# A change to a kernel

A Trainium2 kernel in Tile for eight cores. Each change is traced through the code before it is run; then its result is given, and at the end why.

## The inputs

From the reference program:

~~~python
kernel_name = 'mk_macaron_d1_jaxref_r8_d34b66'
~~~

The reference program's inputs, by name, type and shape, before any split over the cores:

~~~text
L0_attn_hidden_states: bfloat16 [1, 2048, 512]
L0_attn_Wq: bfloat16 [4096, 512]
L0_attn_Wk: bfloat16 [1024, 512]
L0_attn_Wv: bfloat16 [1024, 512]
L0_attn_Wo: bfloat16 [512, 4096]
L0_attn_Wg: bfloat16 [4096, 512]
L0_attn_Win: bfloat16 [32, 512]
L0_attn_dt_bias: bfloat16 [32]
L0_attn_A_log_bias: bfloat16 [32]
L0_attn_gnorm_w: bfloat16 [128]
L0_ffn_router_weight: bfloat16 [64, 512]
L0_ffn_router_bias: bfloat16 [64]
L0_ffn_expert_bias: bfloat16 [64, 512]
~~~

## The kernel

This version passes the check below.

~~~python
import numpy as np
import ml_dtypes
import concourse.bass as bass
import concourse.tile as tile
from concourse import mybir
BF = mybir.dt.bfloat16
F32 = mybir.dt.float32
ACT = mybir.ActivationFunctionType
ALU = mybir.AluOpType
PSUM = bass.MemoryType.PSUM
DRAM = bass.MemoryType.DRAM
GROUPS = [list(range(8))]
CORES = ("core_a", "core_b", "hbm")
P = 128
HID = 512
L = 2048
NCH = 16
NH = 4
def input_shard_spec():
    return {
        "L0_attn_Wq": (CORES, None),
        "L0_attn_Wk": (CORES, None),
        "L0_attn_Wv": (CORES, None),
        "L0_attn_Wg": (CORES, None),
        "L0_attn_Win": (CORES, None),
        "L0_attn_dt_bias": (CORES,),
        "L0_attn_A_log_bias": (CORES,),
        "L0_attn_Wo": (None, CORES),
    }
def _tables():
    inv = 1.0 / 10000.0 ** (np.arange(0, P, 2, dtype=np.float32) / P)
    ang = np.arange(L, dtype=np.float32)[None, :] * inv.astype(np.float32)[:, None]
    cos = np.concatenate([np.cos(ang), np.cos(ang)], 0)
    sin = np.concatenate([-np.sin(ang), np.sin(ang)], 0)
    idx = np.arange(P)
    b16 = lambda a: np.ascontiguousarray(a.astype(ml_dtypes.bfloat16))
    sel = np.zeros((P, 8, P), np.float32)
    for n in range(8):
        for s in range(8):
            for t in range(16):
                sel[s * 16 + t, n, n * 16 + t] = 1.0
    return dict(
        cs=b16(np.stack([cos, sin], 1)),
        ident=b16(np.eye(P)),
        ident32=np.eye(P, dtype=np.float32),
        ones=b16(np.full((P, P), 1.0 / P)),
        sel=b16(sel),
        tri=(idx[:, None] <= idx[None, :]).astype(np.float32),
        one32=np.ones((P, P), np.float32),
        mask=np.where(idx[None, :] >= idx[:, None], 0.0, -1e30).astype(np.float32),
    )
def kernel(tc: tile.TileContext, ins: dict, outs: list) -> None:
    from contextlib import ExitStack
    nc = tc.nc
    out = outs[0]
    x_d = ins["L0_attn_hidden_states"]
    with ExitStack() as es:
        const = es.enter_context(tc.tile_pool(name="const", bufs=1))
        big = es.enter_context(tc.tile_pool(name="big", bufs=1))
        work = es.enter_context(tc.tile_pool(name="work", bufs=2))
        small = es.enter_context(tc.tile_pool(name="small", bufs=4))
        psum = es.enter_context(tc.tile_pool(name="psum", bufs=1, space=PSUM))
        dram = es.enter_context(tc.tile_pool(name="dram", bufs=1, space=DRAM))
        def pst(tag, bufs, shape=(P, 512), dt=F32):
            return psum.tile(list(shape), dt, name="ps_" + tag, tag=tag, bufs=bufs)
        ET = mybir.EngineType
        es.enter_context(
            tc.manual_schedule(engines={ET.Activation, ET.PE, ET.DVE, ET.Pool, ET.SP})
        )
        nc.scalar.preload_act_table_set("natural_log_exp_and_others")
        pid = nc.sync.partition_id()
        xv = x_d.rearrange("o (a n r t) h -> (o r) a n t h", a=2, n=8, r=8, t=16)
        xb = []
        for a in range(2):
            t = big.tile([P, HID], BF, name=f"xb{a}", tag="vw", bufs=7)
            nc.sync.dma_start(
                out=t[:],
                in_=xv[bass.ds(pid, 1), a].rearrange("o n t h -> (o n) t h"),
            )
            xb.append(t)
        tab = _tables()
        def load_const(name, dt, q):
            arr = tab[name]
            d = nc.inline_tensor(arr, name=f"c_{name}")
            t = const.tile(list(arr.shape), dt, name=name)
            q.dma_start(out=t[:], in_=d[:])
            return t
        def load_in(name, shape, src, q=nc.sync):
            t = const.tile(shape, BF, name=name)
            q.dma_start(out=t[:], in_=src)
            return t
        def load_w(key, rows):
            nt = rows // P
            tag = {"Wq": "ktok", "Wg": "vtok", "Wo": "gate", "Wv": "vw", "Wk": "vw"}[key]
            t = big.tile([P, nt, HID], BF, name="raw_" + key, tag=tag, bufs={"gate": 4, "vw": 7}.get(tag, 1))
            nc.sync.dma_start(
                out=t[:], in_=ins["L0_attn_" + key].rearrange("(a p) h -> p a h", p=P)
            )
            return t
        ident = load_const("ident", BF, nc.gpsimd)
        rw = load_in("rw", [64, HID], ins["L0_ffn_router_weight"][:, :], nc.scalar)
        rbB = load_in("rbB", [P, 64], ins["L0_ffn_router_bias"][:].partition_broadcast(P))
        eb_raw = load_in("eb_raw", [64, HID], ins["L0_ffn_expert_bias"][:, :])
        eb = const.tile([64, HID], BF, name="eb")
        wv = load_w("Wv", 128)
        win = load_in("raw_Win", [NH, HID], ins["L0_attn_Win"][:, :])
        wk = load_w("Wk", 128)
        wq = load_w("Wq", 512)
        wg = load_w("Wg", 512)
        gw = load_in("gw", [P, 1], ins["L0_attn_gnorm_w"][:].unsqueeze(1))
        alog = load_in("alog", [P, NH], ins["L0_attn_A_log_bias"][:].partition_broadcast(P))
        dtb = load_in("dtb", [P, NH], ins["L0_attn_dt_bias"][:].partition_broadcast(P))
        wo = load_w("Wo", 512)
        tri = load_const("tri", F32, nc.gpsimd)
        one32 = load_const("one32", F32, nc.gpsimd)
        ident32 = load_const("ident32", F32, nc.gpsimd)
        ones = load_const("ones", BF, nc.gpsimd)
        mask = load_const("mask", F32, nc.gpsimd)
        nc.gpsimd.tensor_scalar(eb[:], eb_raw[:], 0.5, None, op0=ALU.mult)
        eps = const.tile([P, 1], F32, name="eps")
        nc.vector.memset(eps[:], 1e-5)
        sl = lambda i: slice(i * P, (i + 1) * P)
        rot = [0]
        def alt(shape=(P, 512), dt=F32):
            tags = [("y", 2), ("s", 1), ("c", 1), ("ss", 1), ("y", 2), ("o", 1)]
            t = tags[rot[0] % 6]
            rot[0] += 1
            return pst(t[0], t[1], shape, dt)
        rwT = const.tile([P, 4, 64], BF, name="rwT")
        rwT32 = const.tile([P, 4, 64], F32, name="rwT32")
        nws = const.tile([P, 64], F32, name="nws")
        id2 = const.tile([P, 64], BF, name="id2")
        neg1 = const.tile([P, P], BF, name="neg1")
        nc.vector.memset(neg1[:], -1.0)
        def w_r():
            pt = alt((P, 4, 64), BF)
            for kt in range(4):
                nc.tensor.transpose(pt[:, kt, :], rw[:, sl(kt)], ident[:64, :64])
            nc.scalar.copy(rwT[:], pt[:])
        def w_r2():
            pn = alt((P, 64))
            for kt in range(4):
                nc.tensor.matmul(
                    pn[:], neg1[:], rwT[:, kt, :], start=kt == 0, stop=kt == 3
                )
            nc.scalar.copy(nws[:], pn[:])
        def ln_stats(src, n=P):
            st = small.tile([P, 6], F32, name="st", tag="st")
            nc.vector.bn_stats(st[:n], src)
            mv = small.tile([P, 2], F32, name="mv", tag="mv")
            nc.vector.bn_aggr(mv[:n], st[:n])
            yield 0
            rs = small.tile([P, 1], F32, name="rs", tag="rs")
            nc.scalar.activation(rs[:n], mv[:n, 1:2], ACT.Ln, bias=eps[:n])
            nc.scalar.activation(rs[:n], rs[:n], ACT.Exp, scale=-0.5)
            return mv, rs
        def normed_T(src, mv, rs, dst, n=P):
            h = work.tile([P, HID], BF, name="h", tag="h")
            nc.vector.tensor_scalar(
                h[:n], src, mv[:n, 0:1], rs[:n], op0=ALU.subtract, op1=ALU.mult
            )
            yield 0
            p = pst("proj", 2, (P, 4, P), BF)
            for kt in range(4):
                nc.tensor.transpose(p[:, kt, :n], h[:n, sl(kt)], ident[:n, :n])
            nc.scalar.copy(
                dst.rearrange("p s k f -> p k s f"),
                p[:].rearrange("p k (s f) -> p k s f", s=2),
            )
        def ffn_steps(src, dst, n=P, ps=None, slow=False, pT=None, centre=False, xtag=None):
            lo = src.dtype == BF
            centre = centre or lo
            pj = ps or (lambda shape=(P, 512), dt=F32: pst("proj", 2, shape, dt))
            p = pT or (alt((P, 4, P), BF) if lo else pj((P, 4, P)))
            idt = ident if lo else ident32
            if pT is None:
                for kt in range(4):
                    nc.tensor.transpose(p[:, kt, :n], src[:, sl(kt)], idt[:n, :n])
            xT = work.tile([P, 4, P], BF if lo else F32, name="xT", tag="xT" if lo else "x2T", bufs=2 if lo else 1)
            nc.scalar.copy(xT[:, :, :n], p[:, :, :n])
            yield 0
            mv, rs = yield from ln_stats(src, n)
            if ps:
                ngm = small.tile([P, 1], F32, name="ngm", tag="ngm")
                nc.vector.tensor_scalar(ngm[:n], mv[:n, 0:1], -1.0, None, op0=ALU.mult)
                xc = work.tile([P, HID], F32, name="xc", tag="lt", bufs=1)
                nc.scalar.activation(xc[:n], src, ACT.Identity, bias=ngm[:n])
            elif centre and not lo:
                xc = work.tile([P, HID], F32, name="xc", tag="lt", bufs=1)
                nc.gpsimd.tensor_scalar(xc[:n], src, mv[:n, 0:1], None, op0=ALU.subtract)
            yield 0
            pl = (alt if lo else pj)((P, 64))
            wt = rwT if lo else rwT32
            for kt in range(4):
                nc.tensor.matmul(
                    pl[:n], xT[:, kt, :n], wt[:, kt, :], start=kt == 0, stop=kt == 3
                )
            yield 1
            lg = small.tile([P, 64], F32, name="lg", tag="lg", bufs=2)
            if lo:
                nc.vector.scalar_tensor_tensor(
                    lg[:n], nws[:n], mv[:n, 0:1], pl[:n], op0=ALU.mult, op1=ALU.add
                )
            nc.vector.scalar_tensor_tensor(
                lg[:n], lg[:n] if lo else pl[:n], rs[:n], rbB[:n], op0=ALU.mult, op1=ALU.add
            )
            m8 = small.tile([P, 8], F32, name="m8", tag="m8")
            nc.vector.max(m8[:n], lg[:n])
            nm = small.tile([P, 1], F32, name="nm", tag="nm")
            nc.vector.tensor_scalar(nm[:n], m8[:n, 0:1], -1.0, None, op0=ALU.mult)
            if slow:
                yield 0
            if lo:
                xc = work.tile([P, HID], F32, name="xc", tag=xtag, bufs=1)
                nc.vector.tensor_scalar(xc[:n], src, mv[:n, 0:1], None, op0=ALU.subtract)
            ex = small.tile([P, 64], F32, name="ex", tag="ex", bufs=2)
            z = small.tile([P, 1], F32, name="z", tag="z")
            nc.scalar.activation(ex[:n], lg[:n], ACT.Exp, bias=nm[:n], accum_out=z[:n])
            yield 1
            w = small.tile([P, 64], BF, name="w", tag="w")
            ws = small.tile([P, 1], F32, name="ws", tag="ws")
            nc.vector.scalar_tensor_tensor(
                w[:n], lg[:n], m8[:n, 7:8], ex[:n], op0=ALU.is_ge, op1=ALU.mult,
                accum_out=ws[:n],
            )
            if slow:
                yield 0
            pw = pj((64, P), BF)
            nc.tensor.transpose(pw[:, :n], w[:n], ident[:n, :n])
            s2 = small.tile([P, 1], F32, name="s2", tag="s2")
            nc.vector.reciprocal(s2[:n], z[:n])
            u = small.tile([P, 1], F32, name="u", tag="u")
            nc.vector.scalar_tensor_tensor(
                u[:n], ws[:n], s2[:n], rs[:n], op0=ALU.mult, op1=ALU.mult
            )
            yield 0
            wT = small.tile([64, P], BF, name="wT", tag="wT")
            nc.vector.tensor_copy(wT[:, :n], pw[:, :n])
            yield 0
            pm = pj()
            halves = (slice(0, 256), slice(256, HID)) if ps else (slice(0, HID),)
            for f in halves:
                nc.tensor.matmul(pm[:n, f], wT[:, :n], eb[:, f], start=True, stop=True)
            t = work.tile([P, HID], F32, name="t", tag="fft", bufs=2)
            if not (ps or centre):
                c = small.tile([P, 1], F32, name="c", tag="c")
                nc.vector.tensor_scalar(
                    c[:n], mv[:n, 0:1], u[:n], -0.5, op0=ALU.mult, op1=ALU.mult
                )
            nc.vector.tensor_scalar(u[:n], u[:n], 0.5, 1.0, op0=ALU.mult, op1=ALU.add)
            if not (ps or centre):
                nc.vector.tensor_scalar(
                    t[:n], src, u[:n], c[:n], op0=ALU.mult, op1=ALU.add
                )
            else:
                if ps:
                    yield 0
                f = halves[0]
                nc.vector.tensor_scalar(
                    t[:n, f], xc[:n, f], u[:n], mv[:n, 0:1], op0=ALU.mult, op1=ALU.add
                )
                for f in halves[1:]:
                    nc.scalar.activation(
                        t[:n, f], xc[:n, f], ACT.Identity, bias=mv[:n, 0:1], scale=u[:n]
                    )
            yield 1
            for f in halves:
                nc.vector.scalar_tensor_tensor(
                    dst[:, f], pm[:n, f], s2[:n], t[:n, f], op0=ALU.mult, op1=ALU.add
                )
        def exchange(cc, k, dst, src, pattern, repeat):
            kw = dict(repeat=pattern) if repeat else dict(rearrange=pattern)
            inc = cc.remote_dma_broadcast_einops(dst, src, remote_sem=cc.sems[k], **kw)
            cc.wait_inc(cc.sems[k], inc, acquire=[dst])
        evs = [big.tile([P, 2, 8, 4, 64], BF, name=f"ev{a}", tag=f"ev{a}") for a in range(2)]
        every = [big.tile([P, 4, 8, P], BF, name=f"hc{a}", tag=f"hc{a}") for a in range(2)]
        x1 = [big.tile([P, HID], F32, name=f"x1_{a}") for a in range(2)]
        cc1 = es.enter_context(ExitStack())
        ccg = cc1.enter_context(
            tc.collective(replica_groups=GROUPS, shared_outs=[e[:] for e in evs], sems=4)
        )
        def pre(a):
            t = x1[a]
            yield from ffn_steps(xb[a][:], t[:], xtag=("lt", "tmp")[a])
            mv, rs = yield from ln_stats(t[:])
            yield 1
            hn = work.tile([P, 2, 4, 64], BF, name="hn", tag="hn")
            yield from normed_T(t[:], mv, rs, hn[:])
            incs = [
                ccg.remote_dma_broadcast_einops(
                    evs[a][:, i],
                    hn[:, i],
                    remote_sem=ccg.sems[2 * a + i],
                    repeat="R p k f -> S p R k f",
                )
                for i in range(2)
            ]
            for i in range(2):
                ccg.wait_inc(ccg.sems[2 * a + i], incs[i], acquire=[evs[a][:, i]])
            yield 1
        def wT4(dst, srcs, scale=None):
            p = alt((P, 4, P), BF)
            for i, s in enumerate(srcs):
                nc.tensor.transpose(p[:, i, :], s, ident[:])
            if scale is None:
                nc.scalar.copy(dst, p[:])
            else:
                nc.scalar.activation(dst, p[:], ACT.Copy, scale=scale)
        wvT = const.tile([P, 4, 132], BF, name="wvT")
        wkT = const.tile([P, 4, P], BF, name="wkT")
        wgT = const.tile([P, NH, 4, P], BF, name="wgT")
        wqT = const.tile([P, NH, 4, P], BF, name="wqT")
        woT = const.tile([P, NH, HID], BF, name="woT")
        gw32 = const.tile([P, 1], F32, name="gw32")
        nA = const.tile([P, NH], F32, name="nA")
        def w_v():
            wT4(wvT[:, :, 0:P], [wv[:, 0, sl(k)] for k in range(4)])
            pw_ = alt((P, 4, NH), BF)
            for kt in range(4):
                nc.tensor.transpose(pw_[:, kt, :], win[:, sl(kt)], ident[:NH, :NH])
            nc.scalar.copy(wvT[:, :, P : P + NH], pw_[:])
        def w_k():
            wT4(wkT[:], [wk[:, 0, sl(k)] for k in range(4)])
        def w_g(h):
            wT4(wgT[:, h], [wg[:, h, sl(k)] for k in range(4)])
        def w_q(h):
            wT4(wqT[:, h], [wq[:, h, sl(k)] for k in range(4)])
        def w_o(h):
            wT4(
                woT[:, h, :].rearrange("p (a b) -> p a b", a=4),
                [wo[:, k, sl(h)] for k in range(4)],
                gw32[:],
            )
        def hcopy(a):
            for i in range(2):
                for kt in range(4):
                    nc.vector.tensor_copy(
                        every[a][:, kt, 4 * i : 4 * i + 4].rearrange(
                            "p n (r t) -> p n r t", r=8
                        ),
                        evs[a][:, i, :, kt, :].rearrange("p r (n t) -> p n r t", n=4),
                    )
        recv = [big.tile([P, 8, HID], BF, name=f"recv{a}") for a in range(2)]
        gate, qT, qe, vw, dec = {}, {}, {}, {}, {}
        ktok = big.tile([P, NCH, P], BF, name="ktok", tag="ktok")
        vtok = big.tile([P, NCH, P], BF, name="vtok", tag="vtok")
        bcol = big.tile([P, NCH, NH], F32, name="bcol")
        cdec = big.tile([P, NCH, NH], F32, name="cdec")
        wcol = big.tile([P, NCH, NH], F32, name="wcol")
        def grp(g, kt):
            return evs[g // 2][:, g % 2, :, kt, :].rearrange(
                "p r (n t) -> p n r t", n=4
            )
        zt = small.tile([P, NCH, NH], F32, name="zt", tag="zt", bufs=1)
        def v_dt(n2):
            p = alt((P, 2, 256))
            c0 = n2 * 2
            for j in range(2):
                for kt in range(4):
                    nc.tensor.matmul(
                        p[:, j, 0:132],
                        every[c0 // 8][:, kt, c0 % 8 + j, :],
                        wvT[:, kt, :],
                        start=kt == 0,
                        stop=kt == 3,
                    )
            nc.scalar.copy(vtok[:, c0 : c0 + 2, :], p[:, :, 0:P])
            nc.vector.tensor_tensor(
                zt[:, c0 : c0 + 2, :],
                p[:, :, P : P + NH],
                dtb[:].unsqueeze(1).broadcast_to([P, 2, NH]),
                op=ALU.add,
            )
        def dt_chain():
            W = NCH * NH
            s32 = lambda nm: small.tile([P, NCH, NH], F32, name=nm, tag=nm, bufs=1)
            fl = lambda t: t[:].rearrange("p a b -> p (a b)")
            na = s32("na")
            nc.vector.scalar_tensor_tensor(
                na[:], zt[:], -1.0, zt[:], op0=ALU.mult, op1=ALU.min
            )
            nc.scalar.activation(na[:], na[:], ACT.Exp)
            nc.scalar.activation(na[:], na[:], ACT.Ln, bias=1.0)
            dt = s32("dt")
            nc.vector.scalar_tensor_tensor(
                dt[:], zt[:], 0.0, na[:], op0=ALU.max, op1=ALU.add
            )
            g = s32("g")
            nc.vector.tensor_tensor(
                g[:], dt[:], nA[:].unsqueeze(1).broadcast_to([P, NCH, NH]), op=ALU.mult
            )
            nc.vector.tensor_scalar(dt[:], dt[:], 1e-18, None, op0=ALU.max)
            yield
            pg = alt((P, 2, W))
            nc.tensor.matmul(pg[:, 0, :], tri[:], fl(g), start=True, stop=True)
            nc.tensor.matmul(pg[:, 1, :], one32[:], fl(g), start=True, stop=True)
            Gc = s32("Gc")
            nc.vector.tensor_copy(fl(Gc), pg[:, 0, :])
            nc.scalar.activation(dt[:], dt[:], ACT.Ln)
            nc.scalar.activation(fl(cdec), pg[:, 1, :], ACT.Exp)
            yield
            pr = alt((W, P))
            nc.tensor.transpose(pr[:], fl(Gc), ident32[:])
            grow = small.tile([W, P], F32, name="grow", tag="grow", bufs=1)
            nc.vector.tensor_copy(grow[:], pr[:])
            erow = small.tile([W, P], BF, name="erow", tag="erow", bufs=1)
            nc.scalar.activation(erow[:], pr[:], ACT.Exp)
            nc.gpsimd.dma_start(out=gd[:], in_=grow[:])
            nc.gpsimd.dma_start(out=ed[:], in_=erow[:])
            nc.vector.tensor_tensor(bcol[:], dt[:], Gc[:], op=ALU.subtract)
            wl = s32("wl")
            nc.vector.tensor_tensor(fl(wl), pg[:, 1, :], fl(bcol), op=ALU.add)
            nc.scalar.activation(wcol[:], wl[:], ACT.Exp)
        gd = dram.tile([NCH * NH, P], F32, name="gd")
        ed = dram.tile([NCH * NH, P], BF, name="ed")
        def fetch(pair, which, store, q=nc.sync):
            if pair >= NCH // 2:
                return
            src = (gd, ed)[which]
            rs = slice(pair * 8, pair * 8 + 8)
            t = work.tile(
                [P, 8 * P], (F32, BF)[which], name=("Gb", "eGb")[which], tag=("Gb", "eGb")[which]
            )
            q.dma_start(
                out=t[:], in_=src[rs, :].rearrange("a b -> (a b)").partition_broadcast(P)
            )
            store[pair] = t[:].rearrange("p (n h i) -> p n h i", n=2, h=NH)
        def gate_mm(g, h, early=True):
            if g not in gate:
                gate[g] = big.tile([P, NH, 512], BF, name="gate", tag="gate", bufs=4)
            p = alt() if early else pst("proj", 2)
            for kt in range(4):
                nc.tensor.matmul(
                    p[:], wgT[:, h, kt, :], grp(g, kt), start=kt == 0, stop=kt == 3
                )
            sg = work.tile([P, 512], F32, name="sg", tag=("lt", "tmp")[h % 2], bufs=1)
            nc.scalar.activation(sg[:], p[:], ACT.Tanh, scale=0.5)
            return g, h, p, sg
        def gate_mul(g, h, p, sg):
            nc.vector.scalar_tensor_tensor(
                gate[g][:, h, :], sg[:], 1.0, p[:], op0=ALU.add, op1=ALU.mult
            )
        def gate_unit(g, h):
            gate_mul(*gate_mm(g, h))
        def qk_unit(g, h, early=False):
            if g not in qT:
                qT[g] = big.tile([P, NH + 1, 512], BF, name="qT", tag="qT", bufs=3)
            raw = work.tile([P, 512], BF, name="raw", tag="raw", bufs=4)
            sw = work.tile([P, 512], BF, name="sw", tag="sw", bufs=4)
            p = alt() if early else pst("proj", 2)
            for kt in range(4):
                w = wkT[:, kt, :] if h == 4 else wqT[:, h, kt, :]
                nc.tensor.matmul(p[:], w, grp(g, kt), start=kt == 0, stop=kt == 3)
            nc.scalar.copy(raw[:], p[:])
            nc.sync.dma_start(out=sw[0:64], in_=raw[64:128])
            nc.sync.dma_start(out=sw[64:128], in_=raw[0:64])
            return g, h, raw, sw
        def rope(unit):
            g, h, raw, sw = unit
            gs = slice(g * 512, (g + 1) * 512)
            nc.vector.tensor_tensor(raw[:], raw[:], cs_t[:, 0, gs], op=ALU.mult)
            nc.vector.tensor_tensor(sw[:], sw[:], cs_t[:, 1, gs], op=ALU.mult)
            nc.vector.tensor_tensor(qT[g][:, h, :], raw[:], sw[:], op=ALU.add)
        def k_transpose(g):
            p = pst("proj", 2, (P, 4, P), BF)
            for j in range(4):
                nc.tensor.transpose(p[:, j, :], qT[g][:, NH, sl(j)], ident[:])
            nc.vector.tensor_copy(ktok[:, g * 4 : g * 4 + 4, :], p[:])
        Gbs, eGbs, gms = {}, {}, {}
        def p_gm(c):
            if c >= NCH:
                return
            gm = work.tile([P, NH, P], F32, name="gm", tag="gm")
            nc.gpsimd.tensor_tensor(
                gm[:],
                Gbs[c // 2][:, c % 2],
                mask[:].unsqueeze(1).broadcast_to([P, NH, P]),
                op=ALU.add,
            )
            gms[c] = gm
        def a_dec(c):
            if c >= NCH:
                return
            gm = gms.pop(c)
            dec[c] = big.tile([P, NH, P], BF, name="dec", tag="dec", bufs=5)
            for h in range(NH):
                nc.scalar.activation(
                    dec[c][:, h, :], gm[:, h, :], ACT.Exp, bias=bcol[:, c, h : h + 1]
                )
        def p_vw(c):
            if c >= NCH - 1:
                return
            vw[c] = big.tile([P, NH, P], BF, name="vw", tag="vw", bufs=7)
            nc.gpsimd.tensor_tensor(
                vw[c][:],
                vtok[:, c, :].unsqueeze(1).broadcast_to([P, NH, P]),
                wcol[:, c, :].unsqueeze(2).broadcast_to([P, NH, P]),
                op=ALU.mult,
            )
        def p_qe(c):
            if c >= NCH:
                return
            if c > 0:
                qe[c] = big.tile([P, NH, P], BF, name="qe", tag="qe", bufs=3)
                (nc.gpsimd if c >= 13 else nc.vector).tensor_tensor(
                    qe[c][:],
                    qT[c // 4][:, 0:NH, sl(c % 4)],
                    eGbs[c // 2][:, c % 2],
                    op=ALU.mult,
                )
        state = {}
        def t_scores(c):
            if c >= NCH:
                return
            cs = sl(c % 4)
            qt = qT[c // 4]
            ps = pst("s", 1, (P, NH, P))
            nc.tensor.matmul(ps[:], qt[:, NH, cs], qt[:, 0:NH, cs], start=True, stop=True)
            state["s", c] = ps
        def v_sd(c):
            if c >= NCH:
                return
            sd = work.tile([P, NH, P], BF, name="sd", tag="sd")
            nc.vector.tensor_tensor(sd[:], state.pop(("s", c))[:], dec[c][:], op=ALU.mult)
            state["sd", c] = sd
        def t_y(c):
            py = pst("y", 2, (P, NH, P))
            nc.tensor.matmul(
                py[:], vtok[:, c, :], state.pop(("sd", c))[:], start=True, stop=c == 0
            )
            if c > 0:
                sb = state["S"]
                for h in range(NH):
                    nc.tensor.matmul(
                        py[:, h, :], sb[:, h, :], qe[c][:, h, :], start=False, stop=h == NH - 1
                    )
            state["py", c] = py
        def t_cs(c):
            if c >= NCH - 1:
                return
            pc = pst("c", 1, (P, NH, P))
            nc.tensor.matmul(pc[:], ktok[:, c, :], vw[c][:], start=True, stop=True)
            state["pc"] = pc
        def p_S(c):
            if c >= NCH - 1 or c == 0:
                return
            tmp = work.tile([P, NH, P], F32, name="tmp", tag="tmp", bufs=1)
            nc.gpsimd.tensor_tensor(
                tmp[:],
                state["S"][:],
                cdec[:, c, :].unsqueeze(2).broadcast_to([P, NH, P]),
                op=ALU.mult,
            )
            state["tmp"] = tmp
        def v_S(c):
            if c >= NCH - 1:
                return
            pc = state.pop("pc")
            sb = work.tile([P, NH, P], BF, name="sb", tag="sb")
            if c == 0:
                nc.vector.tensor_copy(sb[:], pc[:])
            else:
                nc.vector.tensor_tensor(sb[:], pc[:], state.pop("tmp")[:], op=ALU.add)
            state["S"] = sb
        def a_sq(c):
            sq = work.tile([P, NH, P], BF, name="sq", tag="sq")
            nc.scalar.activation(sq[:], state["py", c][:], ACT.Square)
            state["sq", c] = sq
        def v_yg(c):
            yg = work.tile([P, NH, P], BF, name="yg", tag="yg", bufs=3)
            nc.vector.tensor_tensor(
                yg[:], state.pop(("py", c))[:], gate[c // 4][:, :, sl(c % 4)], op=ALU.mult
            )
            state["yg", c] = yg
        def t_ss(c):
            pss = pst("ss", 1, (P, NH, P))
            nc.tensor.matmul(
                pss[:], ones[:], state.pop(("sq", c))[:], start=True, stop=True
            )
            state["ss", c] = pss
        def a_ln(c):
            lt = work.tile([P, NH, P], F32, name="lt", tag="lt", bufs=1)
            nc.scalar.activation(lt[:], state.pop(("ss", c))[:], ACT.Ln, bias=eps[:])
            state["lt", c] = lt
        def a_rr(c):
            lt = state.pop(("lt", c))
            rr = work.tile([P, NH, P], BF, name="rr", tag="rr")
            nc.scalar.activation(rr[:], lt[:], ACT.Exp, scale=-0.5)
            state["rr", c] = rr
        def v_yn(c):
            if c < 0:
                return
            yg = state["yg", c]
            nc.vector.tensor_tensor(yg[:], yg[:], state.pop(("rr", c))[:], op=ALU.mult)
        def t_o(c):
            if c < 0:
                return
            yg = state.pop(("yg", c))
            po = pst({NCH - 1: "c", NCH - 2: "s"}.get(c, "o"), 1)
            for h in range(NH):
                nc.tensor.matmul(
                    po[:], yg[:, h, :], woT[:, h, :], start=h == 0, stop=h == NH - 1
                )
            state["po", c] = po
        def a_ob(c):
            if c < 0:
                return
            if c % 2 == 0 and c < NCH - 2:
                state["o"] = work.tile([P, 2, HID], BF, name="ob", tag="ob")
            nc.scalar.copy(state["o"][:, c % 2, :], state.pop(("po", c))[:])
        def send(c, lone=False):
            if c < 0 or (c % 2 == 0 and not lone):
                return
            n = c % 8
            lo = n if lone else n - 1
            exchange(
                cc,
                c - 6 if lone else c // 2,
                recv[c // 8][:, lo : n + 1, :],
                state["o"][:, lo % 2 : n % 2 + 1, :],
                "R (S t) c f -> S (R t) c f",
                False,
            )
        ov = out.rearrange("o (a n r t) h -> (o a) n t r h", a=2, n=8, r=8, t=16)
        def finish_steps(a, n0, n1, res, k, ps=None, off=0, brk=(1, 3, 5, 7)):
            np_ = (n1 - n0) * 16
            pT = None
            if ps:
                pa = ps()
                nc.tensor.matmul(
                    pa[:np_], id2[:, off:], res, start=True, stop=False,
                    skip_group_check=True,
                )
                pT = ps((P, 4, P))
                for kt in range(4):
                    nc.tensor.matmul(
                        pT[:, kt, :np_],
                        res[:, sl(kt)],
                        id2[:, off:],
                        start=kt == 0,
                        stop=False,
                        skip_group_check=True,
                    )
                yield 0
            else:
                pa = pst("proj", 2)
            new = []
            for n in range(n0, n1):
                nc.tensor.matmul(
                    pa[:np_],
                    sel[:, n - n0, :np_],
                    recv[a][:, n, :],
                    start=n == n0 and not ps,
                    stop=n == n1 - 1,
                    skip_group_check=bool(ps),
                )
                new.append(n)
                if n not in brk:
                    continue
                if ps:
                    for m in new:
                        for kt in range(4):
                            nc.tensor.matmul(
                                pT[:, kt, :np_],
                                recv[a][:, m, sl(kt)],
                                sel[:, m - n0, :np_],
                                start=False,
                                stop=m == n1 - 1 and kt == 3,
                                skip_group_check=True,
                            )
                new = []
                yield 0
            if ps:
                x2 = pa
            else:
                x2 = work.tile([P, HID], F32, name="x2", tag="x2", bufs=2)
                nc.vector.tensor_tensor(x2[:np_], pa[:np_], res, op=ALU.add)
            yield 1
            ob = work.tile([P, HID], BF, name="fo", tag="fo", bufs=2)
            yield from ffn_steps(x2[:np_], ob[:np_], np_, ps, k == 0, pT, k == 1)
            yield 0
            for i, f in enumerate((slice(0, 256), slice(256, HID)) if ps else (slice(0, HID),)):
                exchange(
                    cc, 10 + k + i, fin[a][n0 * 16 : n1 * 16, :, f], ob[:np_, f],
                    "R p f -> S p R f", True,
                )
            yield 1
            for n in range(n0, n1):
                if (k == 0 and n in (2, 5)) or (k == 1 and n == 3):
                    yield 1
                q = (nc.sync, nc.scalar, nc.gpsimd)[0 if k == 2 or n < (2, 3)[k] else 2]
                q.dma_start(out=ov[a, n], in_=fin[a][n * 16 : (n + 1) * 16])
            yield 1
        pend = []
        def U(g, h):
            pend.append(qk_unit(g, h, True))
        def R():
            if pend:
                rope(pend.pop(0))
        gates = [(g, h) for g in range(4) for h in range(NH)]
        def ng(n=1):
            for _ in range(n):
                gate_unit(*gates.pop(0))
        def warm():
            p = pst("proj", 2)
            nc.tensor.matmul(
                p[:], ident[:], wqT[:, 0].rearrange("p a b -> p (a b)"), start=True, stop=True
            )
        G_ = dict(A=pre(0), B=pre(1))
        W_ = dict(r=w_r, n=w_r2, v=w_v, k=w_k)
        for w_ in """
            r A1 n A2 A3 A4 B1 B2 A5 B3 A6 v A7 A8 k q0 A9 Q1 B4 D D D D A10 E1 A11 A12 c B5
            q2 D D B6 B7 q3 B8 g0 g1 U4 B9 B10 g2 U0 B11 B12 h g3
        """.split():
            if w_[0] in "AB":
                next(G_[w_[0]], None)
            elif w_[0] == "q":
                w_q(int(w_[1]))
            elif w_[0] == "g":
                w_g(int(w_[1]))
            elif w_[0] == "D":
                warm()
            elif w_[0] == "U":
                U(0, int(w_[1]))
            elif w_ == "Q1":
                qp = alt((P, 4, P), BF)
                for i in range(4):
                    nc.tensor.transpose(qp[:, i, :], wq[:, 1, sl(i)], ident[:])
            elif w_ == "E1":
                nc.scalar.copy(wqT[:, 1], qp[:])
            elif w_ == "c":
                cs_t = load_const("cs", BF, nc.gpsimd)
            elif w_[0] == "h":
                hcopy(0)
            else:
                W_[w_]()
        nc.gpsimd.tensor_tensor(id2[:], ident[:, :64], ident[:, 64:], op=ALU.add)
        nc.gpsimd.tensor_scalar(nws[:], nws[:], 1.0 / HID, None, op0=ALU.mult)
        nc.gpsimd.tensor_tensor(
            rwT32[:], rwT[:], nws[:].unsqueeze(1).to_broadcast([P, 4, 64]), op=ALU.add
        )
        nc.vector.tensor_scalar(gw32[:], gw[:], 0.5, None, op0=ALU.mult)
        nc.scalar.activation(nA[:], alog[:], ACT.Exp)
        nc.vector.tensor_scalar(nA[:], nA[:], -1.0, None, op0=ALU.mult)
        cc1.close()
        for n2 in range(4):
            v_dt(n2)
        U(0, 1)
        U(0, 2)
        hcopy(1)
        R()
        for n2 in range(4, 8):
            v_dt(n2)
        sel = load_const("sel", BF, nc.sync)
        fin = [
            big.tile([P, 8, HID], BF, name=f"fin{a}", tag=f"hc{a}") for a in range(2)
        ]
        cc = es.enter_context(
            tc.collective(
                replica_groups=GROUPS,
                shared_outs=[t[:] for t in recv + fin],
                sems=14,
            )
        )
        va = dt_chain()
        next(va)
        U(0, 3)
        w_o(0)
        w_o(1)
        next(va)
        R()
        U(1, 4)
        list(va)
        w_o(2)
        w_o(3)
        R()
        U(1, 0)
        R()
        fetch(0, 0, Gbs, nc.gpsimd)
        fetch(0, 1, eGbs, nc.gpsimd)
        U(1, 1)
        R()
        U(1, 2)
        R()
        U(1, 3)
        R()
        nc.scalar.preload_act_table_set("exp_and_others")
        p_gm(0)
        p_gm(1)
        ng(1)
        ng(1)
        k_transpose(0)
        fetch(1, 0, Gbs)
        fetch(1, 1, eGbs)
        ng(1)
        R()
        ng(2)
        a_dec(0)
        ng(1)
        R()
        a_dec(1)
        ng(1)
        R()
        p_gm(2)
        p_qe(0)
        p_qe(1)
        p_gm(3)
        fetch(2, 0, Gbs)
        fetch(2, 1, eGbs)
        p_vw(0)
        p_vw(1)
        ng(1)
        R()
        k_transpose(1)
        U(2, 4)
        ng(1)
        a_dec(2)
        p_gm(4)
        p_vw(2)
        ng(2)
        a_dec(3)
        p_gm(5)
        p_vw(3)
        fetch(3, 0, Gbs)
        R()
        ng(2)
        a_dec(4)
        p_vw(4)
        p_vw(5)
        ng(3)
        t_scores(0)
        v_sd(0)
        nc.scalar.preload_act_table_set("natural_log_exp_and_others")
        U(2, 0)
        U(2, 1)
        units = [(2, 2), (2, 3)] + [(3, h) for h in (4, 0, 1, 2, 3)]
        fa = finish_steps(0, 0, 8, x1[0][:], 0)
        fa_at = {(8, 0): 1, (8, 1): 1, (9, 1): 1, (10, 0): 1, (10, 1): 1, (11, 0): 2,
                 (11, 1): 1, (12, 2): 1, (12, 0): 1, (12, 1): 1, (13, 0): 1, (13, 1): 1, (14, 0): 1,
                 }
        def fa_step(c, i):
            for _ in range(fa_at.get((c, i), 0)):
                next(fa)
        done_k = [2]
        def split_x1():
            xs = work.tile([P, 2, HID], BF, name="xs", tag="gm")
            nc.gpsimd.tensor_copy(xs[64:128, 0], x1[1][64:128])
            nc.gpsimd.tensor_tensor(
                xs[64:128, 1], x1[1][64:128], xs[64:128, 0], op=ALU.subtract
            )
            nc.sync.dma_start(out=xs[0:64, 0], in_=xs[64:128, 1])
            return xs
        for c in range(NCH - 1):
            t_y(c)
            t_scores(c + 1)
            t_cs(c)
            fa_step(c, 2)
            t_o(c - 2)
            p_S(c)
            a_sq(c)
            a_dec(c + 5)
            v_sd(c + 1)
            v_S(c)
            v_yn(c - 1)
            fa_step(c, 0)
            t_ss(c)
            a_ob(c - 2)
            a_ln(c)
            if c < NCH - 2:
                a_rr(c)
            v_yg(c)
            if pend:
                u = pend.pop(0)
                rope(u)
                if u[1] == 4:
                    done_k.append(u[0])
            if units:
                u = units.pop(0)
                pend.append(qk_unit(*u))
            if done_k and c % 4 == 2:
                k_transpose(done_k.pop(0))
            p_qe(c + 2)
            p_vw(c + 6)
            p_gm(c + 6)
            send(c - 2, c >= 14)
            if c % 2 == 0:
                if c:
                    fetch(c // 2 + 2, 1, eGbs)
                fetch(c // 2 + 4, 0, Gbs)
            fa_step(c, 1)
            if c == NCH - 6:
                xs = split_x1()
        ptags = [0]
        def palt(shape=(P, 512), dt=F32):
            t = [("s", 1), ("y", 2), ("c", 1), ("y", 2), ("ss", 1)][ptags[0] % 5]
            ptags[0] += 1
            return pst(t[0], t[1], shape, dt)
        fc = finish_steps(1, 5, 8, xs[:, 0], 2, palt, 16, (5, 6, 7))
        ops = dict(y=t_y, sq=a_sq, rr=a_rr, ss=t_ss, ln=a_ln, o=t_o, yn=v_yn, yg=v_yg)
        for w_ in """            y15 sq15 rr14 A Bi B ss15 ln15 rr15 A A B B o13 yn14 B b13 B o14 B yg15 yn15 B b14 B o15 A C1
            B b15 A B C2 B B C3 B B A C3 C4 C5 C6 C7 C8 C9 C10 B C11 C12 C13 C14 C15 B C16
        """.split():
            name = w_.rstrip("0123456789")
            n = int(w_[len(name) :] or 0)
            if w_ == "Bi":
                fb = finish_steps(1, 0, 5, x1[1][0:80], 1, brk=(1, 3, 4))
            elif name == "A":
                next(fa)
            elif name == "B":
                next(fb)
            elif name == "C":
                next(fc)
            elif name == "b":
                if n == 14:
                    state["o"] = work.tile([P, 2, HID], BF, name="ob", tag="ob")
                a_ob(n)
                send(n, True)
            else:
                ops[name](n)
        list(fb)
        list(fc)
~~~

## The check

Each version is built for the chip and then run in the instruction-level simulator with its race detector on. The run must end, and the outputs must be finite and agree with the reference within bounds. A version can fail by a data race, a semaphore race, a deadlock, NaN or inf, wrong values, a read of memory that it has not written, or a refusal by the build. The simulator fills memory that was never written with NaN and refuses most reads of bytes that still belong to an earlier tile. Tile gives a tile its slot at its first write; tiles of one tag take their slots in the order in which the code first writes them, while other ready work may be reordered; a deadlock over slots is found when the kernel is built.

## Change 1, to the kernel above

~~~diff
--- before.py
+++ after.py
@@ -706,11 +706,12 @@
             nc.tensor.matmul(
                 p[:], ident[:], wqT[:, 0].rearrange("p a b -> p (a b)"), start=True, stop=True
             )
+        held = {}
         G_ = dict(A=pre(0), B=pre(1))
         W_ = dict(r=w_r, n=w_r2, v=w_v, k=w_k)
         for w_ in """
-            r A1 n A2 A3 A4 B1 B2 A5 B3 A6 v A7 A8 k q0 A9 Q1 B4 D D D D A10 E1 A11 A12 c B5
-            q2 D D B6 B7 q3 B8 g0 g1 U4 B9 B10 g2 U0 B11 B12 h g3
+            r A1 n A2 A3 A4 B1 B2 A5 B3 A6 A7 A8 v k Q0 A9 Q1 B4 D D A10 E0 E1 A11 A12 c B5
+            q2 D D B6 B7 q3 B8 g0 g1 B9 B10 U4 g2 U0 B11 B12 h g3
         """.split():
             if w_[0] in "AB":
                 next(G_[w_[0]], None)
@@ -722,12 +723,15 @@
                 warm()
             elif w_[0] == "U":
                 U(0, int(w_[1]))
-            elif w_ == "Q1":
+            elif w_[0] == "Q":
+                n = int(w_[1])
                 qp = alt((P, 4, P), BF)
                 for i in range(4):
-                    nc.tensor.transpose(qp[:, i, :], wq[:, 1, sl(i)], ident[:])
-            elif w_ == "E1":
-                nc.scalar.copy(wqT[:, 1], qp[:])
+                    nc.tensor.transpose(qp[:, i, :], wq[:, n, sl(i)], ident[:])
+                held[n] = qp
+            elif w_[0] == "E":
+                n = int(w_[1])
+                nc.scalar.copy(wqT[:, n], held.pop(n)[:])
             elif w_ == "c":
                 cs_t = load_const("cs", BF, nc.gpsimd)
             elif w_[0] == "h":
~~~

### Trace

1. The diff in order.
   - `held = {}` is a new Python dict, with no device effect.
   - Order string, first line: `v` moves behind `A7 A8`. `q0` becomes `Q0` at its place, with its copy split out as `E0` behind `A10`. Four `D` become two.
   - Order string, second line: `U4` moves behind `B9 B10`.
   - `Q` branch: PSUM from `alt((P, 4, P), BF)`, four transposes of `wq[:, n, sl(i)]`, and the tile kept in `held[n]`.
   - `E` branch: `nc.scalar.copy(wqT[:, n], held.pop(n)[:])`, which writes SBUF tile `wqT`, slice n.

2. Parsing. `Q0` and `Q1` both match `w_[0] == "Q"`, giving n = 0 and 1. `E0` and `E1` pop keys 0 and 1, both set earlier. Lower-case `q2`, `q3` still reach `w_q`. The `A`/`B` test uses `w_[0] in "AB"`, so no word is captured by the wrong branch. No KeyError arises.

3. PSUM tags through `alt`, indexed by `rot`.
   - Before the change: r=0 (y), A1=1 (s), n=2 (c), A4=3 (ss), B1=4 (y), v=5 (o) and 6 (y), k=7 (s), q0=8 (c), Q1=9 (ss), B4=10 (y).
   - After: A7 and A8 use `pj`, which is tag proj, not `alt`. So v=5 and 6, k=7, Q0=8 (c), Q1=9 (ss), B4=10 (y). The sequence is identical.

4. Can the held tile of Q0 block anyone? Its c slot is next asked for at rot 14 (14 % 6 = 2). After B4 (10) come q2=11 (o) and q3=12 (y), then g0=13 (s), g1=14 (c). `E0` stands far before g1 in the order, so its copy frees c. Q1's ss slot at 9 is next wanted at 15, behind `E1`. Neither holding period spans a new request for its own tag.

5. Do Q0's and Q1's slots free in time? c was last held by `pn` of `n`, read by `nc.scalar.copy(nws[:], pn[:])` before `A2`. ss was held by A4's `pl`, whose last reader is the `lg` instruction of `A5`. Both readers precede the new first writes in code. B4 takes the y slot of rot 4, read by B1's `xT` copy; v's second tile took rot 0's. No cycle follows from these tags.

6. Tag proj, two slots. A6 `pw`, A8 `pm`, then D, D. The first D takes `pw`'s slot, read by A7's `wT` copy. The second takes `pm`'s, read by A9's final `scalar_tensor_tensor`. A9 is in front of both. The later users find these slots released after the matmuls, since `warm` gives `p` no reader.

7. Operands of the new code. A bf16 transpose into a bf16 PSUM tile of shape (P, 4, P) is 1024 bytes per partition, within one 2 KiB bank. ScalarE copies bf16 from PSUM to bf16 SBUF, which the Trainium skill's PSUM page allows: reads of any dtype at element alignment. Legal, and the same form as the old `E1`.

8. Who reads `wqT[:, 0]`, and when is it written? The readers are `qk_unit` for h = 0 and also `warm`:
   `p[:], ident[:], wqT[:, 0].rearrange("p a b -> p (a b)"), start=True, stop=True`.
   In the passing code, `q0` calls `w_q(0)`, which runs `wT4(wqT[:, h], ...)`: four transposes and a copy into `wqT[:, 0]`. That stands before `Q1 B4 D D D D`, so each D reads written bytes.

9. After the change the order is `k Q0 A9 Q1 B4 D D A10 E0 E1`. `Q0` writes only PSUM. The first write of `wqT` anywhere is `E0`. Could another line write it earlier? `const.tile([P, NH, 4, P], BF, name="wqT")` only declares it; `w_q` is called for 2 and 3 later; no memset touches it; `raw_Wq` is a different tile in `big`. So both `D` matmuls come in front of every write of `wqT`.

10. Could a scheduler move the D matmuls behind E0? Program order gives D a read before E0's write, so any edge between the two is write-after-read, E0 after D. PE order is also held by `tc.manual_schedule(engines={... ET.PE ...})`. Nothing orders D after E0. Since Tile gives a slot at the first write, at D the tile has not even received one; its bytes, 512 bf16 = 1 KiB per partition for slice 0, hold nothing of this tile.

11. Does it matter that `p` of `warm` has no reader? The values go nowhere: the next proj user starts with a transpose or `start=True`. So no NaN reaches an output and the numbers stay right. The fault is the read itself: the moving operand is never-written memory, NaN-filled in the simulator, or without an assigned place at the time of the read.

12. Remaining moves. `v` behind A8: `wvT` is next read in `v_dt`, much later. `U4` behind B10: `qk_unit(0, 4)` reads `wkT` (written by `k`) and `evs[0]` (acquired in A12), both still earlier. `U0` reads `wqT[:, 0]` after `E0`. `pend` order stays U4, U0, and `rope` runs only after `cs_t` from `c`. B9 and B10 use no `alt`, so rotation is unchanged there as well.

13. Weighing. The tags, slots and later reads close. The two `warm` matmuls read `wqT[:, 0]` before its first write on every schedule. The forecast is a read of unwritten memory; a refusal at build over the slotless tile or a NaN notice is the lesser possibility.

Verdict before the run: it reads memory that it has not written, or goes out of bounds (chance of passing: 4 in 100).

### Result

The version read memory that it had not written, or went out of bounds.

~~~text
concourse.bass_interp.WorkerFailure: Worker process crashed during simulation: 1 (exit code 1), 2 (exit code 1), 3 (exit code 1), 4 (exit code 1), 5 (exit code 1), 6 (exit code 1), 7 (exit code 1), 8 (exit code 1)
Worker 1 raised RuntimeError: Attempt to read data for sbuf tensor wqT_178 (id: 42) accessed memory that's uninitialized
(The other workers' errors are in this exception's `raised`, and on stderr.)
~~~

## Trying a fix

Steps 9 and 11 found this fault: the message's `wqT_178` is the tile `wqT`, read by the two `D` matmuls of `warm` before `E0`, its first write. A repair must supply a written operand; `wkT`, filled by `k` before both `D`, does so and keeps the new order.

~~~diff
--- before.py
+++ after.py
@@ -705,5 +705,5 @@
             p = pst("proj", 2)
             nc.tensor.matmul(
-                p[:], ident[:], wqT[:, 0].rearrange("p a b -> p (a b)"), start=True, stop=True
+                p[:], ident[:], wkT[:].rearrange("p a b -> p (a b)"), start=True, stop=True
             )
         held = {}
~~~

`wkT` is [P, 4, P] in bf16, so its flattened view has the same 512 columns, and `w_k` writes all of it before `Q0`. Nothing writes it again. The `proj` and `alt` slot order stays as traced, and the matmuls wait only for an earlier ScalarE copy, so no cycle is expected. The remaining risk is a second fault from the moved `v` or `U4`, whose operands all appear written in time. Chance of passing: 94 in 100.

The patched version passed the check.

The run confirms that reading `wkT` removes the uninitialized read and that nothing behind it fails the check; the patched version was not run on a chip. The patch cures the fault and gives up no part of the change. By the code, placing `D D` behind `E0` would be another mend; that order was not run.

The forecast's "wait only for an earlier ScalarE copy" is false: by the code the two matmuls also wait for `proj` slots, whose last readers, in `A7` and `A9`, are VectorE instructions.

## Why change 1 failed

The rule comes from the check: a plain matmul's operand must be written before it is read, even when the product is discarded. Before the change `q0` protected the `warm` line, since its copy into SBUF stood ahead of every `D`.

On a chip the product is dead: `p` of `warm` has no reader, and later `proj` users begin with a transpose or `start=True`, which overwrites. Stale SBUF values would reach no output, so by the code only the checker objects (not run).

The trace in hindsight. The forecast was right. Step 9 decided it, with step 8 showing that `q0` had protected the same `warm` line in the passing kernel. Step 11 holds where it says that the D result has no reader. The result settles the doubt in step 13 between a build refusal, a NaN notice and an unwritten read: the program was built and the simulator stopped at the read.

The recount of `alt` in step 3 holds: 0 to 10 fall on the same tags before and after. Its remark that `A7` uses `pj` is false: `A7` takes no PSUM tile and only reads the `pw` that `A6` took, which leaves the count unchanged. The patched version passed, so the moves that steps 4 to 6 and 12 cleared hid no second fault that the check finds.

To carry over. When a transpose-and-copy helper is split so that the SBUF copy comes later, list every reader of that SBUF slice between the old and new places of the copy, including filler matmuls whose result nobody uses.
